# A change to a kernel

A Trainium2 kernel in raw Bass. Each change is traced through the code before it is run; then its result is given, and at the end why.

## The inputs

The reference program's inputs, by name, type and shape:

~~~text
x: float32 [8, 128, 512]
ctx_4096: float32 [8, 128, 512]
L0_ffn_weight: float32 [512, 512]
L0_ffn_bias: float32 [512]
L1_xattn_Wq: float32 [512, 4096]
L1_xattn_bq: float32 [4096]
L1_xattn_Wkv: float32 [512, 2048]
L1_xattn_bkv: float32 [2048]
L1_xattn_Wo: float32 [4096, 512]
L1_xattn_bo: float32 [512]
L1_ffn_W_base: float32 [512, 512]
L1_ffn_b_base: float32 [512]
L1_ffn_W_gate: float32 [8, 512]
L1_ffn_W_thr: float32 [512]
L1_ffn_b_thr: float32 [1]
L1_ffn_A_w: float32 [8, 16, 512]
L1_ffn_B_w: float32 [8, 512, 16]
L2_xattn_Wt: float32 [128, 128]
L2_xattn_Wp: float32 [128, 128]
L2_xattn_Wg: float32 [128, 128]
L2_xattn_Wz: float32 [128, 16]
L2_xattn_gn_w: float32 [128]
L2_xattn_gn_b: float32 [128]
L2_ffn_up: float32 [16, 32, 128]
L2_ffn_down: float32 [16, 128, 32]
L2_ffn_perm: int32 [512]
L3_xattn_Wq: float32 [4096, 512]
L3_xattn_Wk: float32 [1024, 512]
L3_xattn_Wv: float32 [1024, 512]
L3_xattn_Wd: float32 [512, 4096]
L3_ffn_w1: float32 [1376, 512]
L3_ffn_w2: float32 [1376, 512]
L3_ffn_w3: float32 [512, 1376]
~~~

## The kernel

This version passes the check below. Parts that the changes do not touch are left out, as marked.

~~~python
from contextlib import ExitStack
import numpy as np
import concourse.bass as bass
from concourse import mybir
ALU = mybir.AluOpType
ACT = mybir.ActivationFunctionType
AX = mybir.AxisListType
F32, F32R, I32 = mybir.dt.float32, mybir.dt.float32r, mybir.dt.int32
P = 128
D = 512
K_CH = D // P
N_BATCH = 8
# ... lines 13 to 31 left out
def product(pe, out, lhs, rhs, first=True, last=True):
    terms = [(a, b) for l, r in zip(lhs, rhs) for n, a in enumerate(l) for m, b in enumerate(r) if n + m < 2]
    for t, (a, b) in enumerate(terms):
        i = pe.matmul(out, a, b, start=first and t == 0, stop=last and t == len(terms) - 1)
# ... lines 36 to 67 left out
def dft_matrices():
# ... lines 69 to 87 left out
    voa, vob = c.copy(), s.copy()
    voa[L - 1] -= c.sum(0)
    vob[L - 1] -= s.sum(0)
    iodd = np.where(imag, s, c).T * (2.0 / (2 * L))
    mats = [qa, qb, va, vb, voa, vob, woa, wob, icorr, ieven, iodd]
# ... lines 93 to 114 left out
def block_scale(dve, v, absmax, inv, s_in, count):
    dve.wait_ge(s_in, 16 * count)
    dve.tensor_reduce(absmax[:], v[:], AX.X, ALU.max, apply_absolute_value=True)
# ... lines 118 to 124 left out
class SignedTiles:
# ... lines 126 to 128 left out
    def __init__(self, nc, stack, name, codes, first, total):
        self.src, self.dst = codes
        self.first, self.total = first, total
        sb = lambda n, shape, dt=F32: stack.enter_context(nc.sbuf_tensor(name + n, shape, dt))
        sem = lambda n: stack.enter_context(nc.semaphore(name + n))
# ... lines 134 to 144 left out
    def load(self, sp, n):
        if n < self.total:
            if n > 0:
                sp.wait_ge(self.s_sign, 15 * n)
            sp.dma_start(self.v[:], code_rows(self.src, self.first + n)).then_inc(self.s_in, 16)
    def store(self, sp, n):
        sp.wait_ge(self.s_coded, n + 1)
        sp.dma_start(code_rows(self.dst, self.first + n), self.u[:]).then_inc(self.s_out, 16)
# ... lines 153 to 183 left out
class SharedTiles:
# ... lines 185 to 187 left out
    def __init__(self, nc, stack, name, codes, first, total):
        self.src, self.dst = codes
        self.first, self.total = first, total
        sb = lambda n, shape: stack.enter_context(nc.sbuf_tensor(name + n, shape, F32))
        sem = lambda n: stack.enter_context(nc.semaphore(name + n))
# ... lines 193 to 203 left out
    def load(self, sp, n):
        if n < self.total:
            if n > 0:
                sp.wait_ge(self.s_sign, self.SIGNS * n)
            sp.dma_start(self.v[:], code_rows(self.src, self.first + n)).then_inc(self.s_in, 16)
    def store(self, sp, n):
        sp.wait_ge(self.s_coded, n + 1)
        sp.dma_start(code_rows(self.dst, self.first + n), self.u[:]).then_inc(self.s_out, 16)
# ... lines 212 to 228 left out
                act.wait_ge(self.s_step, at - self.PER + 1)
            act.activation(self.sign[:, at % self.PER], self.v[:], ACT.Sign, bias=self.shift[:, k:k + 1],
                           scale=self.shifts[k][0]).then_inc(self.s_sign, 1)
    def sums(self, pool, n, u):
        for k in range(self.PER * u, self.PER * (u + 1)):
            at = self.SIGNS * n + k
            sign = self.sign[:, at % self.PER]
            pool.wait_ge(self.s_sign, at + 1)
            pool.tensor_scalar(sign, sign, 0.5 * NF4_RISES[k], 0.0 if k else 0.5 * sum(NF4_RISES[:14]) - 1.0, ALU.mult, ALU.add)
            pool.drain()
            pool.tensor_tensor(self.u[:], self.u[:], sign, ALU.add).then_inc(self.s_step, 1)
            pool.drain()
        if u == self.UNITS - 2:
            pool.tensor_tensor(self.u[:], self.u[:], wide(self.absmax), ALU.mult).then_inc(self.s_coded, 1)
QUAD = 4
class QuadNorm:
    def __init__(self, sb, name):
        self.stats = sb(name + "_stats", [P, QUAD, 6])
        self.mv = sb(name + "_mean_var", [P, QUAD, 2])
        self.var, self.rstd, self.tmp = (sb(name + x, [P, QUAD]) for x in ("_var", "_rstd", "_tmp"))
    def rates(self, dve, xs):
        for j in range(QUAD):
            dve.bn_stats(self.stats[:, j], xs[j])
        dve.drain()
        self.rates_of_stats(dve)
    def rates_of_stats(self, dve):
        for j in range(QUAD):
            dve.bn_aggr(self.mv[:, j], self.stats[:, j])
        dve.drain()
        dve.tensor_scalar(self.var[:], self.mv[:, :, 1], EPS, None, ALU.add)
        dve.drain()
        inverse_root(dve, self.rstd[:], self.var[:], self.tmp[:])
    def apply(self, dve, out, x, j):
        return dve.tensor_scalar(out, x, self.mv[:, j, 0:1], self.rstd[:, j:j + 1], ALU.subtract, ALU.mult)
def in_order(*threads):
    due = {t: next(thread) for t, thread in enumerate(threads)}
    while due:
        t = min(due, key=lambda t: (due[t], t))
        at = next(threads[t], None)
        if at is None:
            del due[t]
        else:
            assert at >= due[t]
            due[t] = at
# ... lines 273 to 285 stand in the diff
        start, pitch = START[name]
        return start + pitch * (b % QUAD) + LATER * (b // QUAD)
    with ExitStack() as stack:
        sb = lambda name, shape, dt=F32: stack.enter_context(nc.sbuf_tensor("a_" + name, shape, dt))
        sem = lambda name: stack.enter_context(nc.semaphore("a_" + name))
        two = lambda name, shape, dt=F32: [sb(f"{name}{t}", shape, dt) for t in (0, 1)]
        dft = sb("dft", [P, 2, len(NAMES), P], F32R)
        w8 = sb("w8", [P, K_CH, D], F32R)
        bias8, ident, ones = sb("bias8", [P, D]), sb("ident", [P, P]), sb("ones", [P, P])
# ... lines 295 to 301 stand in the diff
        neg, wsum, wrec = sb("neg", [P, N_BATCH, 4]), sb("wsum", [P, 4]), sb("wrec", [P, N_BATCH, 4])
        top8, next8, ninth = sb("top8", [P, 4, 8]), sb("next8", [P, 4, 8]), sb("ninth", [P, 4, 8])
# ... lines 304 to 314 stand in the diff
        mat = lambda n: [dft[:, a, idx[n]] for a in (0, 1)]
        bank = lambda b, n: ps[:, QUAD * (b // QUAD) + n]
        two_banks = lambda b: ps[:, QUAD * (b // QUAD):QUAD * (b // QUAD) + 2]
        corr_bank = lambda b: bank(b, 2 + b % 2)
        x = lambda b: resid[:, b]
        slot = lambda t, b: t[b // QUAD][:, b % 2]
        halves = lambda t, b: [t[b // QUAD][:, b % 2, a] for a in (0, 1)]
        def spec(b):
            t, j = divmod(b, QUAD)
            return spec_early[:, K_CH * j:K_CH * (j + 1), D * t:D * (t + 1)] if j < 2 else spec_late[t][:, j - 2]
        wprod = lambda b, part: [cs[b // QUAD][:, part, a] for a in (0, 1)]
        xT = lambda b, a: xs[b // QUAD][:, b % 2, a].rearrange("p (c t) -> p c t", c=K_CH)
        four = lambda v: v.rearrange("p (c t) -> p c t", c=K_CH)
        chunk = lambda c: slice(c * P, (c + 1) * P)
        s_ident, s_dft_in, s_w8_in, s_bias = sem("ident"), sem("dft_in"), sem("w8_in"), sem("bias")
        s_x, s_ctx = [sem("x0"), sem("x1")], [sem(f"ctx{i}") for i in range(4)]
        s_dft_high, s_dft, s_wmax = sem("dft_high"), sem("dft"), sem("wmax")
        s_rates = [sem("rates0"), sem("rates1")]
        def ordered(**parts):
            return [(name, b) for _, b, _, name in sorted((at(b, part), b, i, name) for b in B for part, names in parts.items()
                                                          for i, name in enumerate(names.split()))]
        pe_s = Steps(sem("pe"), ordered(spec="va vb voa vob", q="q", corr="corr", wT="wT", we="we", wo="wo", out="out", xT="xT", y="y", xnT="xnT"))
        act_s = Steps(sem("act"), ordered(cs="cs", spec="va vb voa vob", xs="xn1 xs", prod="prod", top="exp", wT="wT", wesum="we", wosum="wo",
                                          xn2="xn2", xT="xT", xn3="xn3", xnT="xnT"))
        dve_s = Steps(sem("dve"), ordered(q="prod", top="neg mask", wT="wT", we="we", wo="wo", x1="x1", xT="xT", x2="x2", xnT="xnT"))
        pool_s = Steps(sem("pool"), ordered(cs="cs", xs="xs", prod="psum plow", even="even", wesum="we welow", wosum="wo wolow", xT="x1b"))
        steps = {"pe": pe_s, "act": act_s, "dve": dve_s, "pool": pool_s}
        def waits(eng, b, *names):
            for who, name in names:
                s = steps[who]
                eng.wait_ge(s.sem, s.value((name, b), 0))
        def rates_known(eng, b, n):
            eng.wait_ge(s_rates[b // QUAD], n)
        block = stack.enter_context(nc.Block())
        @block.sync
        def _(sp):
            def ctx(b):
                if b % QUAD >= 2:
                    waits(sp, b - 2, ("act", "cs"), ("pool", "cs"))
                sp.dma_start(ctx_in[b // QUAD][:, b % 2], w["ctx"][b]).then_inc(s_ctx[2 * (b // QUAD) + b % 2], 16)
            def xs_in(t):
                sp.dma_start(resid[:, QUAD * t:QUAD * t + QUAD], w["x"][QUAD * t:QUAD * t + QUAD].rearrange("b p d -> p b d")).then_inc(s_x[t], 16)
            ctx(0)
            sp.dma_start(raw_dft[:], w["dft"]).then_inc(s_dft_in, 16)
# ... lines 359 to 371 stand in the diff
                done = lambda i, name: pool_s.done(i, (name, b))
                yield at(b, "cs")
                waits(pool, b, ("act", "cs"))
                done(pool.tensor_tensor(halves(cs, b)[1], slot(ctx_in, b), halves(cs, b)[0], ALU.subtract), "cs")
                yield at(b, "xs")
                waits(pool, b, ("act", "xs"))
                done(pool.tensor_tensor(halves(xs, b)[1], slot(xn, b), halves(xs, b)[0], ALU.subtract), "xs")
                yield at(b, "prod")
                t = tq[b // QUAD]
                waits(pool, b, ("dve", "prod"))
                done(pool.tensor_tensor(t[:, 0], t[:, 0], t[:, 1], ALU.add), "psum")
                waits(pool, b, ("act", "prod"))
                done(pool.tensor_tensor(halves(prod, b)[1], t[:, 0], halves(prod, b)[0], ALU.subtract), "plow")
                yield at(b, "even")
                waits(pool, b, ("dve", "mask"))
                e = slot(e_lag, b)
                done(pool.tensor_tensor(e, e, wrec[:, b].unsqueeze(2).broadcast_to([P, 4, P]), ALU.mult), "even")
                for part, n in enumerate(("we", "wo")):
                    yield at(b, n + "sum")
                    t = tw[b // QUAD][:, part]
                    waits(pool, b, ("dve", n))
                    done(pool.tensor_tensor(t[:, 0], t[:, 0], t[:, 1], ALU.add), n)
                    waits(pool, b, ("act", n))
                    done(pool.tensor_tensor(wprod(b, part)[1], t[:, 0], wprod(b, part)[0], ALU.subtract), n + "low")
                yield at(b, "xT")
                if b == 0:
                    pool.wait_ge(s_bias, 16)
                waits(pool, b, ("act", "xn2"))
                done(pool.tensor_tensor(x(b), x(b), bias8[:], ALU.add), "x1b")
            in_order(*(chain(b) for b in B))
        @block.tensor
        def _(pe):
            def prepare():
                yield PREPARED["w8row"]
                pe.wait_ge(s_wmax, 1)
                pe.transpose(ps[0:1, 7, 0:P], wmax[:], ident[:]).then_inc(s_wmax, 1)
                yield PREPARED["w8all"]
                pe.wait_ge(s_wmax, 3)
                pe.matmul(ps[:, 7, 0:1], ones[0:1, :], wmax_all[0:1, :], start=True, stop=True).then_inc(s_wmax, 1)
            def chain(b):
                done = lambda i, name: pe_s.done(i, (name, b))
                first, j = b // QUAD * QUAD, b % QUAD
                def turn(out, src, *wanted):
                    waits(pe, b, *wanted)
                    for c in range(4):
                        i = pe.transpose(out[:, chunk(c)], src(c), ident[:])
                    return i
                yield at(b, "spec")
                if b == 0:
                    pe.wait_ge(s_ident, 16)
                    pe.wait_ge(s_dft, 1)
                if b == QUAD:
                    pe.wait_ge(s_wmax, 5)
                waits(pe, b, ("pool", "cs"))
                for n, name in enumerate(SPEC):
                    if j:
                        waits(pe, b - 1, ("act", name))
                    done(product(pe, bank(b, n), [mat(name)], [halves(cs, b)]), name)
                yield at(b, "q")
                waits(pe, b, ("pool", "xs"))
                if j == 0:
                    waits(pe, first + 3, ("act", "vob"))
                elif j == 1:
                    waits(pe, first, ("dve", "prod"))
                else:
                    waits(pe, b - 2, ("dve", "wo"))
                product(pe, bank(b, 0), [mat("qa")], [halves(xs, b)])
                done(product(pe, bank(b, 1), [mat("qb")], [halves(xs, b)]), "q")
                yield at(b, "corr")
                waits(pe, b, ("pool", "plow"))
                if j >= 2:
                    waits(pe, b - 2, ("dve", "x1"))
                for c in range(4):
                    i = product(pe, corr_bank(b)[:, chunk(c)], [[half[:, chunk(c)] for half in halves(prod, b)]], [mat("icorr")])
                done(i, "corr")
                yield at(b, "wT")
                done(turn(corr_bank(b), lambda c: slot(e_lag, b)[:, c], ("pool", "even"), ("act", "exp")), "wT")
                for part, n in enumerate(("we", "wo")):
                    yield at(b, n)
                    if n == "wo":
                        waits(pe, b, ("dve", "we"))
                    else:
                        waits(pe, b, ("dve", "wT"))
                        if j < 3:
                            waits(pe, b + 1, ("dve", "prod"))
                        else:
                            waits(pe, b - 1, ("dve", "wo"))
                    for m, name in enumerate((("qa", "qb"), ("woa", "wob"))[part]):
                        i = product(pe, bank(b, m), [mat(name)], [hi_lo(wT[b // QUAD])])
                    done(i, n)
                yield at(b, "out")
                waits(pe, b, ("pool", "wolow"))
                done(product(pe, corr_bank(b), [mat("ieven"), mat("iodd")], [wprod(b, 0), wprod(b, 1)]), "out")
                yield at(b, "xT")
                if j >= 2:
                    waits(pe, b - 2, ("dve", "xT"))
                done(turn(bank(b, b % 2), lambda c: slot(xn, b)[:, chunk(c)], ("act", "xn2")), "xT")
                yield at(b, "y")
                if b == 0:
                    pe.wait_ge(s_wmax, 5)
                waits(pe, b, ("dve", "xT"))
                if j >= 2:
                    waits(pe, b - 2, ("dve", "x2"))
                done(product(pe, bank(b, 2 + b % 2), [[xT(b, a)[:, c] for a in (0, 1)] for c in range(K_CH)], [[w8[:, c]] for c in range(K_CH)]), "y")
                yield at(b, "xnT")
                done(turn(bank(b, j), lambda c: slot(xn, b)[:, chunk(c)], ("act", "xn3")), "xnT")
            in_order(prepare(), *(chain(b) for b in B))
        @block.scalar
        def _(act):
            def prepare():
                yield PREPARED["dft"]
                act.wait_ge(s_dft_in, 16)
                act.copy(dft[:, 0], raw_dft[:]).then_inc(s_dft_high, 1)
            def chain(b):
                done = lambda i, name: act_s.done(i, (name, b))
                t, j = b // QUAD, b % QUAD
                def normalized(n):
                    rates_known(act, b, n)
                    return act.activation(slot(xn, b), x(b), ACT.Identity, bias=shift[t][:, j:j + 1], scale=norm[t].rstd[:, j:j + 1])
                yield at(b, "cs")
                act.wait_ge(s_ctx[2 * t + b % 2], 16 * (j // 2 + 1))
                if j >= 2:
# ... lines 494 to 501 stand in the diff
                yield at(b, "xs")
                if j >= 2:
                    waits(act, b - 2, ("pool", "xs"), ("pe", "q"))
                done(normalized(1), "xn1")
                waits(act, b, ("act", "xn1"))
                done(act.copy(halves(xs, b)[0], slot(xn, b)), "xs")
                yield at(b, "prod")
                waits(act, b, ("pool", "psum"))
                if j >= 2:
                    waits(act, b - 2, ("pe", "corr"))
                done(act.copy(halves(prod, b)[0], tq[t][:, 0]), "prod")
                yield at(b, "top")
                waits(act, b, ("dve", "neg"))
                if j >= 2:
                    waits(act, b - 2, ("pe", "wT"))
                for c in range(4):
                    i = act.activation(slot(e_lag, b)[:, c], corr_bank(b)[:, chunk(c)], ACT.Exp, bias=neg[:, b, c:c + 1])
                done(i, "exp")
                yield at(b, "wT")
                waits(act, b, ("pe", "wT"))
                if j:
                    waits(act, b - 1, ("pe", "wo"))
                done(act.copy(wT[t][:, 0], corr_bank(b)), "wT")
                for part, n in enumerate(("we", "wo")):
                    yield at(b, n + "sum")
                    waits(act, b, ("pool", n))
                    if j:
                        waits(act, b - 1, ("pe", "out"))
                    else:
                        waits(act, b + 3, ("pe", "vob"))
                    done(act.copy(wprod(b, part)[0], tw[t][:, part, 0]), n)
                yield at(b, "xn2")
                if j >= 2:
                    waits(act, b - 2, ("pe", "xT"))
                done(normalized(2), "xn2")
                yield at(b, "xT")
                waits(act, b, ("pe", "xT"))
                if j >= 2:
                    waits(act, b - 2, ("pe", "y"))
                done(act.copy(xT(b, 0), four(bank(b, b % 2))), "xT")
                yield at(b, "xn3")
                if j >= 2:
                    waits(act, b - 2, ("pe", "xnT"))
                done(normalized(3), "xn3")
                yield at(b, "xnT")
                waits(act, b, ("pe", "xnT"))
                done(act.copy(xnT[:, 0, :, b * P:(b + 1) * P], four(bank(b, j))), "xnT")
            in_order(prepare(), *(chain(b) for b in B))
        @block.vector
        def _(dve):
            def prepare():
                yield PREPARED["dft"]
                dve.memset(ones[:], 1.0)
                dve.memset(ninth[:], SENTINEL)
                dve.memset(cut[:], SENTINEL)
                dve.wait_ge(s_dft_high, 1)
                dve.tensor_tensor(dft[:, 1], raw_dft[:], dft[:, 0], ALU.subtract).then_inc(s_dft, 1)
                yield PREPARED["w8max"]
                dve.wait_ge(s_w8_in, 16)
                dve.tensor_reduce(wmax[:], raw_w8[:], AX.XY, ALU.max, apply_absolute_value=True).then_inc(s_wmax, 1)
                yield PREPARED["w8row"]
                dve.wait_ge(s_wmax, 2)
                dve.tensor_reduce(wmax_all[0:1, :], ps[0:1, 7, 0:P], AX.X, ALU.max).then_inc(s_wmax, 1)
                yield PREPARED["w8"]
                dve.wait_ge(s_wmax, 4)
                dve.tensor_scalar(w8_scale[:], ps[:, 7, 0:1], 1.0 / 127.0, None, ALU.mult)
                dve.drain()
                dve.reciprocal(w8_inv[:], w8_scale[:])
                dve.drain()
                ROUND = float(3 << 22)
                dve.tensor_scalar(raw_w8[:], raw_w8[:], w8_inv[:], ROUND, ALU.mult, ALU.add)
                dve.drain()
                dve.tensor_scalar(raw_w8[:], raw_w8[:], ROUND, 127.0, ALU.subtract, ALU.min)
                dve.drain()
                dve.tensor_scalar(w8[:], raw_w8[:], -127.0, None, ALU.max).then_inc(s_wmax, 1)
            def quad(t):
                n = norm[t]
                def rates():
                    n.rates_of_stats(dve)
                    dve.drain()
                    dve.scalar_tensor_tensor(shift[t][:], n.mv[:, :, 0], -1.0, n.rstd[:], ALU.mult, ALU.mult).then_inc(s_rates[t], 1)
                yield at(QUAD * t, "rates1")
                dve.wait_ge(s_x[t], 16)
                for j in Q:
                    dve.bn_stats(n.stats[:, j], x(QUAD * t + j))
                dve.drain()
                rates()
                for name, before in (("rates2", "xn1"), ("rates3", "xn2")):
                    yield at(QUAD * t, name)
                    waits(dve, QUAD * t + 3, ("act", before))
                    dve.drain()
                    rates()
            def chain(b):
                done = lambda i, name: dve_s.done(i, (name, b))
                t, j = b // QUAD, b % QUAD
                yield at(b, "q")
                waits(dve, b, ("pe", "q"), ("act", "vob"))
                if j:
                    waits(dve, b - 1, ("pool", "plow"))
                done(dve.tensor_tensor(tq[t][:], two_banks(b), spec(b)[:, 0:2], ALU.mult), "prod")
                yield at(b, "top")
                corr = lambda c: corr_bank(b)[:, chunk(c)]
                waits(dve, b, ("pe", "corr"))
                for c in range(4):
                    dve.max(top8[:, c], corr(c))
                dve.drain()
                dve.tensor_scalar(neg[:, b], top8[:, :, 0], -1.0, None, ALU.mult)
                for c in range(4):
                    i = dve.match_replace(cut[:, c, 0:P], top8[:, c], corr(c), TAKEN)
                done(i, "neg")
                dve.drain()
                for c in range(4):
# ... lines 614 to 624 left out
                dve.tensor_reduce(wsum[:], e, AX.X, ALU.add)
                dve.drain()
                done(dve.reciprocal(wrec[:, b], wsum[:]), "mask")
                yield at(b, "wT")
                waits(dve, b, ("act", "wT"))
                done(dve.tensor_tensor(wT[t][:, 1], corr_bank(b), wT[t][:, 0], ALU.subtract), "wT")
                for part, n in enumerate(("we", "wo")):
# ... lines 632 to 635 left out
                    done(dve.tensor_tensor(tw[t][:, part], two_banks(b), spec(b)[:, 2 * part:2 * part + 2], ALU.mult), n)
                yield at(b, "x1")
                waits(dve, b, ("pe", "out"), ("act", "xn1"))
                done(dve.tensor_tensor(x(b), corr_bank(b), x(b), ALU.add), "x1")
                dve.drain()
                dve.bn_stats(norm[t].stats[:, j], x(b))
                yield at(b, "xT")
                waits(dve, b, ("act", "xT"))
                done(dve.tensor_tensor(xT(b, 1), four(bank(b, b % 2)), xT(b, 0), ALU.subtract), "xT")
                yield at(b, "x2")
                waits(dve, b, ("pe", "y"), ("pool", "x1b"))
                done(dve.scalar_tensor_tensor(x(b), bank(b, 2 + b % 2), w8_scale[:], x(b), ALU.mult, ALU.add), "x2")
                dve.drain()
                dve.bn_stats(norm[t].stats[:, j], x(b))
                yield at(b, "xnT")
                waits(dve, b, ("act", "xnT"))
                done(dve.tensor_tensor(xnT[:, 1, :, b * P:(b + 1) * P], four(bank(b, j)), xnT[:, 0, :, b * P:(b + 1) * P], ALU.subtract), "xnT")
            in_order(prepare(), *(quad(t) for t in (0, 1)), *(chain(b) for b in B))
def grouped_attention(nc, tag, resid, xnT, ctxT, ctxT_dram, w, tables, codes, signed, shared):
# ... lines 655 to 657 left out
    units = n_groups * N_BATCH
# ... lines 659 to 664 left out
    with ExitStack() as stack:
        sb = lambda name, shape, dt=F32: stack.enter_context(nc.sbuf_tensor(tag + name, shape, dt))
        ps = lambda name, shape: stack.enter_context(nc.psum_tensor(tag + name, shape, F32))
        sem = lambda name: stack.enter_context(nc.semaphore(tag + name))
# ... lines 669 to 672 left out
        wo = sb("wo", [P, 2, 2, n_heads, D], F32R)
# ... lines 674 to 683 left out
        ident = sb("ident", [P, P])
# ... lines 685 to 696 left out
        ps_job = ps("ps_job", [P, 2, 512])
        ps_s = ps("ps_s", [P, 2, n_heads, P])
        ps_t = ps("ps_t", [P, n_heads, P])
        ps_v = ps("ps_v", [P, n_heads, P])
        ps_o = ps("ps_o", [P, 2, 512])
# ... lines 702 to 722 left out
        def weight_parts(n):
            g, at = divmod(n, PER)
            kind, j = WEIGHTS[at]
            whole = {"q": wq[:, :, j], "k": wk[:], "v": wv[:], "o": wo[:, g % 2, :, j]}[kind]
# ... lines 727 to 729 left out
        def next_weights_at(c):
            return c >= 0 and (c // HALF) % 2 == 0 and c < units - N_BATCH
        def next_output_at(c):
            return (c // HALF) % 2 == 1 and c < units - N_BATCH
# ... lines 734 to 743 left out
        def _(sp):
            def load(n):
                g, at = divmod(n, PER)
                kind, j = WEIGHTS[at]
                src = {"q": w["wq"][g, j], "k": w["wk"][g], "v": w["wv"][g], "o": w["wo"][g, j]}[kind]
# ... lines 749 to 761 left out
            for dst, src in ([(ident[:], w["ident"])]
# ... lines 763 to 787 left out
        def _(pool):
# ... lines 789 to 796 left out
            if biased:
                pool.wait_ge(s_const, 16 * n_const)
                for b in range(N_BATCH):
                    i = pool.tensor_tensor(resid[:, b], resid[:, b], bo, ALU.add)
                i.then_inc(s_xb, 1)
            for c in range(-HALF, units + 2):
                i = c % HALF
                if jobs_at(c) and rope:
# ... lines 805 to 807 left out
                    elif c > -HALF:
# ... lines 809 to 829 left out
        def _(pe):
            pairs = lambda t: [[t(a, kc) for a in (0, 1)] for kc in range(K_CH)]
            def bank_read(c, job):
# ... lines 833 to 836 left out
                elif rope:
# ... lines 838 to 840 left out
                elif (job, i) == ("q", 3):
                    pe.wait_ge(dve_kv, kv_before(c))
                elif c > -HALF:
                    pe.wait_ge(dve_q, c + HALF)
            pe.wait_ge(s_const, 16 * n_const)
            for c in range(-HALF, units + 2):
# ... lines 847 to 858 left out
                if valid(c, 1):
                    pe.wait_ge(dve_n, c)
                    for h in range(n_heads):
                        m = pe.transpose(ps_t[:, h], prob[:, (c - 1) % 2, h], ident[:])
                    m.then_inc(pe_t, 1)
                if jobs_at(c):
                    g = (c + HALF) // N_BATCH
                    pe.wait_ge(s_w, weight(g, "q", i) + 1)
                    bank_read(c, "q")
                    product(pe, ps_job[:, BANK_Q[i]], pairs(lambda a, kc: wq[:, a, i, kc]), pairs(lambda a, kc: xnT[:, a, kc, tok])).then_inc(pe_q, 1)
# ... lines 869 to 878 left out
                if valid(c, 2):
                    g = (c - 2) // N_BATCH
# ... lines 881 to 884 left out
                    product(pe, ps_o[:, c % 2], [[oT[:, a, h] for a in (0, 1)] for h in range(n_heads)],
                            [[wo[:, g % 2, a, h] for a in (0, 1)] for h in range(n_heads)]).then_inc(pe_o, 1)
# ... lines 887 to 892 left out
                if jobs_at(c) and i == 3:
                    pe.wait_ge(act_vt, c // HALF + 2)
                    for b in range(HALF):
                        m = pe.transpose(ps_job[:, BANK_V, b * P:(b + 1) * P], v_cols[:, b], ident[:])
                    m.then_inc(pe_vt, 1)
        four = lambda bank: ps_job[:, bank].rearrange("p (b t) -> p b t", b=HALF)
        def q_bias(c):
            at = n_heads * ((c + HALF) // N_BATCH) + c % HALF
            return bq[:, at:at + 1] if biased else None
        def k_bias(c):
            g = (c + HALF) // N_BATCH
            return bk[:, g:g + 1] if biased else None
        def v_bias(c):
            g = (c - 1) // N_BATCH
# ... lines 907 to 985 left out
        def _(dve):
# ... lines 987 to 1017 left out
            for c in range(-HALF, units + 2):
                i, nhalf = c % HALF, (c // HALF + 1) % 2
                rots = rots_before(c)
                if valid(c, 0):
                    dve.wait_ge(pe_s, c + 1)
                    if rope:
# ... lines 1024 to 1027 left out
                        dve.tensor_reduce(negmax[:, c % 2], prob[:, c % 2], AX.X, ALU.max, negate=True)
                    else:
                        dve.tensor_reduce(negmax[:, c % 2], ps_s[:, c % 2], AX.X, ALU.max, negate=True)
# ... lines 1031 to 1064 left out
                if valid(c, 2):
                    dve.wait_ge(pe_o, c - 1)
                    x_b = resid[:, (c - 2) % N_BATCH]
# ... lines 1068 to 1076 left out
def expert_group_and_permuted_ffn(nc, resid, xnT, w):
# ... lines 1078 to 1083 left out
    LATER = 52.0
    START = {"cs": (0, 0.5), "g": (3, 1.5), "t1": (9, 1.0), "low": (13, 1.4), "gates": (19, 0), "hT": (26, 0), "ffn": (27, 3.6),
             "norm2": (42, 0), "xs": (47, 1.3), "p": (51, 0.9), "grp": (55, 0), "y2": (58, 0.8), "x2": (58.2, 0.8), "norm3": (62, 0),
             "t3": (67, 1.0), "pick": (71, 2.0), "up": (80, 1.5), "down": (90.5, 6.0), "out": (112, 2.0), "norm4": (121, 0), "t4": (126, 1.0)}
    PREPARED = {"wg": -2, "wm": -1, "wp": 0, "wl": 6, "wB": 6.5, "up": 7, "tables": 7.5, "wb": 14, "down": 24}
    SPLIT = [n for n in PREPARED if n != "tables"]
    def at(t, name, j=0):
        start, pitch = START[name]
        return start + pitch * j + LATER * t
    with ExitStack() as stack:
        sb = lambda name, shape, dt=F32: stack.enter_context(nc.sbuf_tensor("c_" + name, shape, dt))
        sem = lambda name: stack.enter_context(nc.semaphore("c_" + name))
        two = lambda name, shape, dt=F32: [sb(f"{name}{t}", shape, dt) for t in (0, 1)]
# ... lines 1097 to 1103 left out
        group_ones, ident = sb("group_ones", [P, P]), sb("ident", [P, P])
# ... lines 1105 to 1107 left out
        ctx_in = two("ctx_in", [P, QUAD, D])
        cs = two("cs", [P, 2, QUAD, D], F32R)
        acts = cs
        xn = two("xn", [P, 2, D])
        act_f = ctx_in
        gmax, den, weights, wsum, wzero = (two(n, [P, QUAD, m]) for n, m in
                                           (("gmax", 1), ("den", 2), ("weights", E), ("wsum", 1), ("wzero", 1)))
        z = two("z", [P, QUAD, GATES])
        row, grp = two("row", [P, QUAD, 3]), two("grp", [P, QUAD, 3])
        ystats, ymv = two("ystats", [P, QUAD, 6]), two("ymv", [P, QUAD, 2])
        gvar, grstd, gtmp, g_a, g_b = (two(n, [P, QUAD]) for n in ("gvar", "grstd", "gtmp", "g_a", "g_b"))
        norm = [QuadNorm(sb, f"norm{t}") for t in (0, 1)]
        ps = stack.enter_context(nc.psum_tensor("c_ps", [P, 8, 512], F32))
# ... lines 1121 to 1133 left out
        s_ctx = [sem(f"ctx{t}") for t in (0, 1)]
        low_cols, up_cols = K_CH * NL, 4 * P
        flat = lambda v: v if len(v.shape) == 2 else v.rearrange("p k n -> p (k n)")
        sources = {"wg": (wg, small[:, 2], s_small, 11), "wm": (wm, ps[:, 0, 0:P], s_wm, 0), "wp": (wp, small[:, 3], s_small, 11),
# ... lines 1138 to 1152 left out
        dve_s = [Steps(sem(f"dve{t}"), [("xn1", 0), ("xn1", 1)] + of("y") + turned_order("xn1", "t1")[2:] + [("z", 0), ("hw", 0), ("hT", 0)]
                       + of("x1", "xn2", "p") + [("row", 0), ("grp", 0), ("affine", 0)]
                       + of("x2") + turned_order("xn3", "t3") + of("pick", "yT", "x3") + turned_order("xn4", "t4")) for t in (0, 1)]
        pool_s = [Steps(sem(f"pool{t}"), of("cs", "xb") + [(n, j) for j in J for n in ("xs", "xc")] + [("acts", h) for h in H]) for t in (0, 1)]
        steps = {"pe": pe_s, "act": act_s, "dve": dve_s, "pool": pool_s}
        def waits(eng, t, *names):
            for who, name, j in names:
                s = steps[who][t]
                eng.wait_ge(s.sem, s.value((name, j), 0))
# ... lines 1162 to 1164 left out
        high_low = [[xnT[:, a, :, QUAD * P * t:QUAD * P * (t + 1)] for a in (0, 1)] for t in (0, 1)]
        xT = lambda t, a, j: high_low[t][a][:, :, j * P:(j + 1) * P]
# ... lines 1167 to 1169 left out
        bank = lambda t, n: ps[:, QUAD * t + n]
        banks = lambda t: ps[:, QUAD * t:QUAD * (t + 1)]
        block = stack.enter_context(nc.Block())
        @block.sync
        def _(sp):
# ... lines 1175 to 1180 left out
            sp.dma_start(ctx_in[0][:], w["ctx"][0:QUAD].rearrange("b p d -> p b d")).then_inc(s_ctx[0], 16)
            for dst, src in ((ident, w["ident"]), (group_ones, w["group_ones"]), (gn_w, w["gn_w"]), (gn_b, w["gn_b"]),
# ... lines 1183 to 1195 left out
            sp.dma_start(ctx_in[1][:], w["ctx"][QUAD:2 * QUAD].rearrange("b p d -> p b d")).then_inc(s_ctx[1], 16)
# ... lines 1197 to 1223 left out
        def _(pe):
            pe.wait_ge(s_small, 16 * 11)
            pe.matmul(ps[:, 0, 0:P], small[:, 0], small[:, 1], start=True, stop=True).then_inc(s_wm, 1)
            def thread(t):
                done = pe_s[t].done
                def turn(name, made, *before):
                    for j in J:
                        yield at(t, name, j)
                        waits(pe, t, ("dve", made, j), *before)
                        for c in range(4):
                            i = pe.transpose(bank(t, j)[:, chunk(c)], xn[t][:, j % 2, chunk(c)], ident[:])
# ... lines 1235 to 1249 left out
                for j in J:
# ... lines 1251 to 1254 left out
                    done(product(pe, bank(t, j)[:, 0:NL], [[xT(t, a, j)[:, c] for a in (0, 1)] for c in range(K_CH)],
# ... lines 1256 to 1259 left out
                for j in J:
                    i = pe.transpose(bank(t, 0)[:, chunk(j)], hw[t][:, j], ident[:])
                done(i, ("hT", 0))
                for j in J:
# ... lines 1264 to 1266 left out
                    product(pe, bank(t, (j + 1) % 4), [[xT(t, a, j)[:, c] for a in (0, 1)] for c in range(K_CH)],
                            [hi_lo(wb, c) for c in range(K_CH)], last=False)
                    waits(pe, t, ("dve", "hT", 0))
                    done(product(pe, bank(t, (j + 1) % 4), [hi_lo(hT[t], j)], [hi_lo(wB)], first=False), ("ffn", j))
# ... lines 1271 to 1282 left out
                yield from turn("t3", "xn3")
# ... lines 1284 to 1309 left out
                for j in J:
# ... lines 1311 to 1313 left out
                    done(product(pe, bank(t, j), [[xT(t, a, j)[:, c] for a in (0, 1)] for c in range(4)], [[pickT[:, c]] for c in range(4)]), ("out", j))
# ... lines 1315 to 1317 left out
        def _(act):
            def prepare():
                for name in SPLIT:
                    yield PREPARED[name]
# ... lines 1322 to 1324 left out
            def thread(t):
                done = act_s[t].done
                def turned(name):
                    for j in J:
                        yield at(t, name, j)
                        waits(act, t, ("pe", name, j))
                        done(act.copy(xT(t, 0, j), four(bank(t, j))), (name, j))
# ... lines 1332 to 1351 left out
                for j in J:
                    yield at(t, "xs", j)
                    waits(act, t, ("dve", "xn2", j))
                    done(act.copy(xs(t, 0, j), xn[t][:, j % 2]), ("xs", j))
                for j in J:
                    yield at(t, "x2", j)
# ... lines 1358 to 1393 left out
        def _(dve):
# ... lines 1395 to 1405 left out
            def prepare():
                for name in PREPARED:
                    yield PREPARED[name]
# ... lines 1409 to 1414 left out
            def thread(t):
# ... lines 1416 to 1418 left out
                def low(name, j):
                    waits(dve, t, ("act", name, j))
                    done(dve.tensor_tensor(xT(t, 1, j), four(bank(t, j)), xT(t, 0, j), ALU.subtract), (name, j))
# ... lines 1422 to 1451 left out
                dve.tensor_reduce(gmax[t][:], ps_low[:, :, E * R:E * R + E], AX.X, ALU.max)
# ... lines 1453 to 1456 left out
                dve.tensor_reduce(den[t][:, :, 0:1], z[t][:, :, 0:E], AX.X, ALU.add)
# ... lines 1458 to 1467 left out
                dve.tensor_reduce(wsum[t][:], weights[t][:], AX.X, ALU.add)
# ... lines 1469 to 1482 left out
                for j in J:
                    yield at(t, "ffn", j)
                    waits(dve, t, ("pe", "ffn", j), ("pool", "xb", j))
                    done(dve.tensor_tensor(x[t][j], bank(t, (j + 1) % 4), x[t][j], ALU.add), ("x1", j))
# ... lines 1487 to 1489 left out
                apply("xn2", 0)
                apply("xn2", 1)
                for j in (2, 3):
                    yield at(t, "xs", j)
                    waits(dve, t, ("act", "xs", j - 2), ("pool", "xs", j - 2))
                    apply("xn2", j)
# ... lines 1496 to 1524 left out
                for j in J:
                    yield at(t, "x2", j)
                    waits(dve, t, ("act", "yn", j), ("pool", "xc", j))
                    done(dve.tensor_tensor(x[t][j], bank(t, j), x[t][j], ALU.add), ("x2", j))
# ... lines 1529 to 1531 left out
                yield from turned("xn3", "t3", 0)
# ... lines 1533 to 1549 left out
def swiglu(nc, resid, xnT, scratch, ident_dram, out, codes, signed, shared):
# ... lines 1551 to 1568 left out
    jobs = sorted([(token_at(b), "x", b) for b in range(N_BATCH)] + [(weight_at(n), "w", n) for n in range(2 * NH)]
                  + [(rest_at(c), "rest", c) for c in range(NH)])
    turn_index = {(kind, n): i for i, (_, kind, n) in enumerate(jobs)}
    with ExitStack() as stack:
        sb = lambda name, shape, dt=F32: stack.enter_context(nc.sbuf_tensor("e_" + name, shape, dt))
        sem = lambda name: stack.enter_context(nc.semaphore("e_" + name))
# ... lines 1575 to 1578 left out
        ident = sb("ident", [P, P])
        norm = [QuadNorm(sb, f"norm{t}") for t in (0, 1)]
        ps = stack.enter_context(nc.psum_tensor("e_ps", [P, 8, 512], F32))
# ... lines 1582 to 1593 left out
        def views(kind, n, part):
            bank = ps[:, 2 * PAIRS + turn_index[kind, n] % TURNS]
            if kind == "x":
                return xnT[:, part, :, n * P:(n + 1) * P], bank.rearrange("p (c t) -> p c t", c=K_CH)
            if kind == "w":
                r = rows[n // 2]
                return w12[:, n // 2 % RING, n % 2, part, :, 0:r], bank.rearrange("p (q h) -> p q h", q=4)[:, :, 0:r]
            return w3[0:rows[n], part, n], bank[0:rows[n]]
# ... lines 1602 to 1608 left out
        def _(sp):
            sp.dma_start(ident[:], ident_dram).then_inc(s_id, 16)
# ... lines 1611 to 1640 left out
            for b in range(N_BATCH):
                sp.wait_ge(s_x, b + 1)
                sp.dma_start(out[b], resid[:, b]).then_inc(s_out, 16)
            sp.wait_ge(s_out, 16 * N_BATCH)
# ... lines 1645 to 1650 left out
        def _(pe):
            def turns():
                for t, (at, kind, n) in enumerate(jobs):
# ... lines 1654 to 1664 left out
                    for q in range(4):
                        if kind == "x":
                            i = pe.transpose(bank[:, q], xn(n)[:, q * P:(q + 1) * P], ident[:])
                        elif kind == "w":
                            r = rows[n // 2]
                            i = pe.transpose(bank[:, q], nat[0:r, slot % SLOTS, q * P:(q + 1) * P], ident[0:r, 0:r])
                        else:
                            i = pe.transpose(bank[:, q * P:(q + 1) * P], nat[:, slot % SLOTS, q * P:q * P + rows[n]], ident[:])
                    i.then_inc(s_turn, 1)
            def gates():
                for k, (c, half) in enumerate(order):
# ... lines 1676 to 1680 left out
                    for m in (0, 1):
                        i = product(pe, ps[0:r, 2 * pair(c, half) + m], [[w12[:, c % RING, m, a, kc, 0:r] for a in (0, 1)] for kc in range(K_CH)],
                                    [[xnT[:, a, kc, TOK * half:TOK * (half + 1)] for a in (0, 1)] for kc in range(K_CH)])
                    i.then_inc(s_pair, 1)
            def downs():
                for b in range(N_BATCH):
# ... lines 1687 to 1693 left out
                    product(pe, ps[:, b % (2 * PAIRS)], [[hs[0:rows[c], a, c, half, j * P:(j + 1) * P] for a in (0, 1)] for c in range(NH)],
# ... lines 1695 to 1697 left out
        def _(act):
            def turns():
                for t, (at, kind, n) in enumerate(jobs):
# ... lines 1701 to 1704 left out
                    if kind == "rest" and n == 0:
                        act.wait_ge(s_turn, 1 + max(turn_index["x", b] for b in range(N_BATCH)))
# ... lines 1707 to 1710 left out
            def hidden():
                for k, (c, half) in enumerate(order):
# ... lines 1713 to 1717 left out
                    act.activation(silu_g[0:r, k % 2], ps[0:r, 2 * pair(c, half)], ACT.Silu).then_inc(s_silu, 1)
# ... lines 1719 to 1733 left out
        def _(dve):
# ... lines 1735 to 1750 left out
            def hidden():
                for k, (c, half) in enumerate(order):
# ... lines 1753 to 1757 left out
                    dve.tensor_tensor(hid[0:r, k % 2], ps[0:r, 2 * pair(c, half) + 1], silu_g[0:r, k % 2], ALU.mult).then_inc(s_hid, 1)
# ... lines 1759 to 1774 left out
            def results():
                for b in range(N_BATCH):
                    yield REST + 0.9 * NH + DOWN * (b + 1)
                    dve.wait_ge(s_down, b + 1)
                    dve.tensor_tensor(resid[:, b], ps[:, b % (2 * PAIRS)], resid[:, b], ALU.add).then_inc(s_x, 1)
            in_order(norms(), turns(), hidden(), signed_tiles(), shared_tiles(), results())
def four_layers(nc, w, out):
    scratch = nc.dram_tensor("dequantized", w["quantized"].shape, F32, kind="Internal").ap()
    codes = (w["quantized"], scratch)
    with ExitStack() as stack:
        resid = stack.enter_context(nc.sbuf_tensor("resid", [P, N_BATCH, D], F32))
        with nc.sbuf_tensor("spec_early", [P, 2 * K_CH, N_BATCH * P], F32) as spec_early:
            pass
        xnT = stack.enter_context(nc.sbuf_tensor("xnT", [P, 2, K_CH, N_BATCH * P], F32R))
        correlation_and_quantized_ffn(nc, resid, spec_early, xnT, w["layer0"])
        with nc.sbuf_tensor("ctxT", [P, 2, K_CH, N_BATCH * P], F32R) as ctxT:
            grouped_attention(nc, "b_", resid, xnT, ctxT, w["ctxT"], w["gqa1"], None, codes, (0, 13), (13, 8))
        expert_group_and_permuted_ffn(nc, resid, xnT, w["layer12"])
        with nc.sbuf_tensor("ctxT_again", [P, 2, K_CH, N_BATCH * P], F32R) as ctxT:
            grouped_attention(nc, "d_", resid, xnT, ctxT, w["ctxT"], w["gqa3"], w["tables3"], codes, None, (21, 6))
        w3 = scratch[2 * HIDDEN:3 * HIDDEN].rearrange("a b -> (a b)").rearrange("(d h) -> d h", d=D)
        swiglu(nc, resid, xnT, (scratch[0:HIDDEN], scratch[HIDDEN:2 * HIDDEN], w3), w["ident"], out, codes, (27, 3), (30, 3))
def kernel(**inputs):
# ... lines 1798 to 1800 left out
    tokens = N_BATCH * P
# ... lines 1802 to 1808 left out
    constants = {
        "ident": np.eye(P, dtype=np.float32),
        "dft": dft_matrices(),
        "iota": np.arange(D, dtype=np.float32)[None],
        "iota_col": np.arange(D, dtype=np.float32).reshape(K_CH, P).T,
        "group_ones": np.kron(np.eye(8, dtype=np.float32), np.ones((16, 16), np.float32)),
        "cosT": np.concatenate([cos, cos], 0),
        "sinT": np.concatenate([sin, -sin], 0),
        "mask": np.where(np.tril(np.ones((P, P), bool)), 0.0, -1e30).astype(np.float32),
# ... lines 1818 to 1820 left out
    arrays = {
        **constants,
        "x": I["x"], "ctx": I["ctx_4096"],
        "ctxT": I["ctx_4096"].reshape(tokens, K_CH, P).transpose(2, 1, 0),
        "w8": chunks(I["L0_ffn_weight"].T), "bias8": I["L0_ffn_bias"][None],
# ... lines 1826 to 1849 left out
    out = nc.dram_tensor("out_0_dram", (N_BATCH, P, D), F32, kind="ExternalOutput").ap()
    pick = lambda *names: {n.rstrip("13"): d[n] for n in names}
    four_layers(nc, {
        "ident": d["ident"], "ctxT": d["ctxT"], "layer0": d, "layer12": d,
        "gqa1": pick("wq1", "wk1", "wv1", "wo1", "bq1", "bk1", "bv1", "bo1", "ident"),
        "gqa3": pick("wq3", "wk3", "wv3", "wo3", "ident"),
# ... lines 1856 to 1860 left out
~~~

## The check

Each version is built for the chip and then run in the instruction-level simulator with its race detector on. The run must end, and the outputs must be finite and agree with the reference within bounds. A version can fail by a data race, a semaphore race, a deadlock, NaN or inf, wrong values, a read of memory that it has not written, or a refusal by the build. The simulator fills memory that was never written with NaN and refuses most reads of bytes that still belong to an earlier tile.

## Change 1, to the kernel above

~~~diff
--- before.py
+++ after.py
@@ -273,13 +273,13 @@
 def correlation_and_quantized_ffn(nc, resid, spec_early, xnT, w):
     NAMES = ["qa", "qb", "va", "vb", "voa", "vob", "woa", "wob", "icorr", "ieven", "iodd"]
     SPEC = ("va", "vb", "voa", "vob")
-    LATER, PITCH = 52.0, 12.0
+    LATER, PITCH = 13.0, 26.0
     START = {"cs": (0.0, 3.2), "spec": (1.8, 3.2), "rates1": (0.0, 0), "xs": (7.0, PITCH), "q": (15.0, PITCH), "prod": (18.0, PITCH),
              "corr": (21.4, PITCH), "top": (22.8, PITCH), "mask": (27.5, PITCH), "even": (29.3, PITCH), "wT": (30.8, PITCH),
              "we": (32.7, PITCH), "wesum": (35.7, PITCH), "wo": (35.8, PITCH), "wosum": (38.6, PITCH), "out": (42.1, PITCH),
-             "x1": (43.7, PITCH), "rates2": (80.6, 0), "xn2": (84.0, 1.2), "xT": (84.7, 1.2), "y": (87.0, 2.2), "x2": (89.5, 2.2),
-             "rates3": (98.0, 0), "xn3": (101.5, 1.2), "xnT": (102.2, 1.2)}
-    PREPARED = {"dft": -4.0, "w8max": 6.0, "w8row": 6.1, "w8all": 6.2, "w8": 6.3}
+             "x1": (43.7, PITCH), "rates2": (122.6, 0), "xn2": (126.0, 1.2), "xT": (126.7, 1.2), "y": (129.0, 2.2), "x2": (131.5, 2.2),
+             "rates3": (140.0, 0), "xn3": (143.5, 1.2), "xnT": (144.2, 1.2)}
+    PREPARED = {"dft": -4.0, "w8max": 16.6, "w8row": 16.7, "w8all": 16.8, "w8": 16.9}
     Q = range(QUAD)
     B = range(N_BATCH)
     def at(b, name):
@@ -295,7 +295,7 @@
         wmax, wmax_all, w8_scale, w8_inv = sb("wmax", [P, 1]), sb("wmax_all", [P, 1]), sb("w8_scale", [P, 1]), sb("w8_inv", [P, 1])
         ctx_in, xn = two("ctx_in", [P, 2, D]), two("xn", [P, 2, D])
         cs, xs = two("cs", [P, 2, 2, D], F32R), two("xs", [P, 2, 2, D], F32R)
-        tq, tw = two("tq", [P, 2, D]), two("tw", [P, 2, 2, D])
+        tq = two("tq", [P, 2, D])
         prod = two("prod", [P, 2, 2, D], F32R)
         e_lag = two("e_lag", [P, 2, 4, P])
         wT = two("wT", [P, 2, D], F32R)
@@ -304,11 +304,11 @@
         cut, cut2 = sb("cut", [P, 4, P + 8]), sb("cut2", [P, 4, P + 8])
         norm = [QuadNorm(sb, f"norm{t}") for t in (0, 1)]
         shift = two("shift", [P, QUAD])
-        spec0 = sb("spec_late0", [P, 2, 4, D])
+        spec_late = two("spec_late", [P, 2, 4, D])
         with ExitStack() as once:
             raw_dft = once.enter_context(nc.sbuf_tensor("a_raw_dft", [P, len(NAMES), P], F32))
             raw_w8 = once.enter_context(nc.sbuf_tensor("a_raw_w8", [P, K_CH, D], F32))
-        spec_late = [spec0, sb("spec_late1", [P, 2, 4, D])]
+        tw = two("tw", [P, 2, 2, D])
         ps = stack.enter_context(nc.psum_tensor("a_ps", [P, 8, 512], F32))
         TAKEN, SENTINEL = -3.0e38, -2.0e38
         idx = {n: i for i, n in enumerate(NAMES)}
@@ -359,13 +359,15 @@
             xs_in(0)
             ctx(1)
             sp.dma_start(ident[:], w["ident"]).then_inc(s_ident, 16)
+            ctx(QUAD)
+            xs_in(1)
+            sp.dma_start(raw_w8[:], w["w8"]).then_inc(s_w8_in, 16)
+            ctx(QUAD + 1)
             ctx(2)
-            sp.dma_start(raw_w8[:], w["w8"]).then_inc(s_w8_in, 16)
             ctx(3)
             sp.dma_start(bias8[:], w["bias8"].broadcast_to([P, D])).then_inc(s_bias, 16)
-            xs_in(1)
-            for b in range(QUAD, N_BATCH):
-                ctx(b)
+            ctx(QUAD + 2)
+            ctx(QUAD + 3)
         @block.gpsimd
         def _(pool):
             def chain(b):
@@ -494,8 +496,6 @@
                     waits(act, b - 2, ("pe", "vob"))
                 done(act.copy(halves(cs, b)[0], slot(ctx_in, b)), "cs")
                 yield at(b, "spec")
-                if b == QUAD + 2:
-                    act.wait_ge(s_wmax, 5)
                 for n, name in enumerate(SPEC):
                     waits(act, b, ("pe", name))
                     done(act.copy(spec(b)[:, n], bank(b, n)), name)
~~~

### Trace

1. Hunks in order.
- Hunk 1: `LATER` 52 to 13, `PITCH` 12 to 26. `rates2` and all later phases move, and the `PREPARED` w8 steps move from 6.0..6.3 to 16.6..16.9. This alters instruction order on every queue built with `in_order` (PE, ACT, DVE and Pool).
- Hunk 2: `tw` leaves its early allocation place.
- Hunk 3: both `spec_late` tiles are allocated before the `once` scope, and `tw` after it, over the bytes of `raw_dft` and `raw_w8`.
- Hunk 4: the SP loads are reordered: ctx(4), xs_in(1), raw_w8, ctx(5), ctx(2), ctx(3), bias8, ctx(6), ctx(7).
- Hunk 5: ACT loses `act.wait_ge(s_wmax, 5)` at spec of b = 6.

2. Does the timetable still keep each generator monotone, as `assert at >= due[t]` demands? For b = 3: spec 11.4, xs 85, q 93, we 110.7, out 120.1, x1 121.7, xn2 129.6, xT 130.3, y 135.6, x2 138.1, xn3 147.1. For b = 0: x1 43.7, xn2 126, y 129, x2 131.5, xn3 143.5. The quad thread goes 0, 122.6, 140, and x1 of j = 3 at 121.7 comes before rates2. DVE `prepare` goes -4, 16.6, 16.7, 16.9. All of them rise, so this assert does not fire.

3. Space: `tw` holds 2 × 8192 = 16384 bytes per partition, and one `spec_late` tile holds 2·4·512·4 = 16384. One moved out of the reused region and the other moved in, so the total is unchanged.

4. Who reads the bytes under `tw`? `raw_dft` takes 5632 bytes and `raw_w8` takes 8192, together 13824. `tw[0]` covers offsets 0..8191 and `tw[1]` covers 8192..16383. The first writer of `tw[0]` is DVE at `we` of b = 0 (32.7), and of `tw[1]` DVE at `we` of b = 4 (45.7). The last read of `raw_w8` is DVE's `tensor_scalar(w8[:], raw_w8[:], -127.0, ...)` at 16.9. ACT's read of `raw_dft` is ordered before DVE by `dve.wait_ge(s_dft_high, 1)`. Pool and ACT touch `tw` only after ("dve", n). The reads come well before the new writes on one queue, with explicit drains (`dve.drain()`, as in `top` of b = 0 at 22.8) in between. The wait removed from ACT guarded `spec_late[1]` against `raw_w8`, and that overlap is gone, so its removal agrees with hunk 3.

5. SP order: ctx(4) and ctx(5) have b % QUAD < 2 and need no wait. ctx(2) waits for cs of b = 0 from ACT and Pool, ctx(3) for b = 1. ctx(6) waits for cs of b = 4, which, behind ACT's spec copies of b = 3, needs only `s_ctx[2]` at 16, already loaded. ctx(7) is alike with b = 5. No cycle arises on SP from these.

6. PE under the new times. Its threads are `prepare` (16.7, 16.8) and eight chains. Spec of b = 0..3 falls at 1.8, 5.0, 8.2, 11.4. Spec of b = 4 is 1.8 + 3.2·0 + 13 = 14.8. The first q is at 15.0. `in_order` always resumes the smallest due time, so b = 4 is emitted at 14.8, before `prepare` passes 16.7.

7. What does PE issue at 14.8? `if b == QUAD: pe.wait_ge(s_wmax, 5)`. This line lies between hunks 4 and 5 and is unchanged. In the old table it stood at 53.8, after the w8 steps at 6.1 and 6.2.

8. Who raises `s_wmax` to 5?
- Value 1: DVE's `tensor_reduce(wmax...)` at 16.6.
- Value 2: PE's `pe.transpose(ps[0:1, 7, 0:P], wmax[:], ident[:]).then_inc(s_wmax, 1)` at 16.7.
- Value 3: DVE, after `dve.wait_ge(s_wmax, 2)`.
- Value 4: PE's matmul with `ones` at 16.8.
- Value 5: DVE's final `tensor_scalar`.

Increments 2 and 4 sit on the PE queue behind PE's own wait for 5. Could PE pass the wait? The Trainium skill's TensorE page allows only a pull-ahead of weight loads; MATMULs stay in program order, so the transpose cannot get around the blocked stream.

9. State at the stop: DVE reaches the w8max step at 16.6 and raises `s_wmax` to 1, if nothing earlier holds it. DVE's q of b = 0 at 15.0 precedes that: `waits(dve, b, ("pe", "q"), ...)`. PE's q of b = 0 at 15.0 is also behind PE's wait at 14.8. So DVE halts at 15.0, before w8max, and `s_wmax` stays at 0. The cycle therefore holds twice over: PE waits for 5, DVE waits for PE's q.

10. Would the rest be sound if that wait stood elsewhere? At `we` for j < 3 PE executes `waits(pe, b + 1, ("dve", "prod"))`. For b = 0 this stands at 32.7. DVE's prod of b = 1 is due at 15 + 26 = 41 and needs PE's q of b = 1, due on PE at 41.0, behind the wait at 32.7. With PITCH 12 it was 27.0, ahead of 32.7. This is a second certain cycle, independent of the first, and it recurs for b = 1, 2 and in the second quad.

11. Can a race or an unwritten read come first? Before 14.8 the queues hold the spec work of b = 0..3, cs, xn1 and rates. Each PE spec bank waits for ACT's copy of b - 1 (`if j: waits(pe, b - 1, ("act", name))`). ACT's writes go to `spec_early`, on whose bytes `xnT` is written only at 144.2 and later, and `spec_late[0]`, which is plain private space, as before. cs of b = 4 at 13.0 reads `ctx_in[1]` after `s_ctx[2]`, and rates1 of quad 1 waits for `s_x[1]`. No unordered pair shows. Bank 7 is bank(4, 3), whose first spec write stands behind the blocked wait.

12. Weighing: the allocation swap and the removed ACT wait hold together, but the new timetable puts PE's wait for `s_wmax` 5 (14.8) ahead of PE's own increments (16.7, 16.8), and `we` of b ahead of q of b + 1. The first is met on every schedule and the second stands behind it. The forecast is a deadlock early in the first layer.

Verdict before the run: it deadlocks (chance of passing: 2 in 100).

### Result

The version deadlocked.

~~~text
DeadlockException: Deadlock detected!
simulate(): machine quiescent with 27 timeline(s) still parked — deadlock:
  core 0 I-1347: parked on SemWait { wait: SyncWait { sync_type: semaphore, id: 115, ant_name: Some("a_pe"), wait_mode: sem_ge_imm, wait_value: Some(21), wait_reg: None }, receive_overhead_ns: 11 }
  core 0 I-306: parked on SemWait { wait: SyncWait { sync_type: semaphore, id: 112, ant_name: Some("a_wmax"), wait_mode: sem_ge_imm, wait_value: Some(5), wait_reg: None }, receive_overhead_ns: 12 }
  core 0 I-72: parked on SemWait { wait: SyncWait { sync_type: semaphore, id: 116, ant_name: Some("a_act"), wait_mode: sem_ge_imm, wait_value: Some(28), wait_reg: None }, receive_overhead_ns: 0 }
[cut]
~~~

## Trying a fix

Steps 7 to 10 found it: I-306 is PE's `a_wmax` 5; I-1347 is DVE's `a_pe` 21, q of b = 0. Preparation must precede 14.8, as bank 7 is shared; `q` must wait for the preceding `wo`, `we` for no later batch.

~~~diff
--- before.py
+++ after.py
@@ -280,5 +280,5 @@
              "x1": (43.7, PITCH), "rates2": (122.6, 0), "xn2": (126.0, 1.2), "xT": (126.7, 1.2), "y": (129.0, 2.2), "x2": (131.5, 2.2),
              "rates3": (140.0, 0), "xn3": (143.5, 1.2), "xnT": (144.2, 1.2)}
-    PREPARED = {"dft": -4.0, "w8max": 16.6, "w8row": 16.7, "w8all": 16.8, "w8": 16.9}
+    PREPARED = {"dft": -4.0, "w8max": 13.4, "w8row": 13.5, "w8all": 13.6, "w8": 13.7}
     Q = range(QUAD)
     B = range(N_BATCH)
@@ -434,8 +434,6 @@
                 if j == 0:
                     waits(pe, first + 3, ("act", "vob"))
-                elif j == 1:
-                    waits(pe, first, ("dve", "prod"))
                 else:
-                    waits(pe, b - 2, ("dve", "wo"))
+                    waits(pe, b - 1, ("dve", "wo"))
                 product(pe, bank(b, 0), [mat("qa")], [halves(xs, b)])
                 done(product(pe, bank(b, 1), [mat("qb")], [halves(xs, b)]), "q")
@@ -455,8 +453,4 @@
                     else:
                         waits(pe, b, ("dve", "wT"))
-                        if j < 3:
-                            waits(pe, b + 1, ("dve", "prod"))
-                        else:
-                            waits(pe, b - 1, ("dve", "wo"))
                     for m, name in enumerate((("qa", "qb"), ("woa", "wob"))[part]):
                         i = product(pe, bank(b, m), [mat(name)], [hi_lo(wT[b // QUAD])])
~~~

PE's increments at 13.5 and 13.6 now precede its wait at 14.8, and DVE reaches 13.4 needing only loads. DVE's `wo` at 35.8 precedes the next `q` at 41.0, so banks 0 and 1 pass through q, we, wo in turn; DVE's `wT` step already implies its `prod`. Space and counts are unchanged. The main risk is the left-out DVE waits at `we` and `wo`, which likely look only backwards, so a pass is expected. Chance of passing: 87 in 100.

The patched version deadlocked.

~~~text
DeadlockException: Deadlock detected!
simulate(): machine quiescent with 44 timeline(s) still parked — deadlock:
  core 0 I-1224: parked on SemWait { wait: SyncWait { sync_type: semaphore, id: 115, ant_name: Some("a_pe"), wait_mode: sem_ge_imm, wait_value: Some(95), wait_reg: None }, receive_overhead_ns: 8 }
  core 0 I-1226: parked on DeviceAcquire { device: Engine { engine: Activation, component: WAIT_STAGE }, role: OTHER, parts: DeviceParts { mask: 65535, mode: 0 } }
  core 0 I-1228: parked on DeviceAcquire { device: Engine { engine: Activation, component: WAIT_STAGE }, role: OTHER, parts: DeviceParts { mask: 65535, mode: 0 } }
  core 0 I-1230: parked on DeviceAcquire { device: Engine { engine: Activation, component: WAIT_STAGE }, role: OTHER, parts: DeviceParts { mask: 65535, mode: 0 } }
[cut]
~~~

### A second try, on top of the first

The first fault is gone; one that it hid now shows. I-1224 waits for `a_pe` 95, and its neighbours fill Activation's wait stage; the rest is cut. Counting PE's steps by time, 93 is xT of b = 7 (143.3), 94 xnT of b = 0 and 95 y of b = 5, both at 144.2, the lower b first. ACT's xT of b = 7 waits for y of b = 5. PE issues xnT of b = 0 before that y, and it waits for ACT's xn3 at 143.5, behind ACT's 143.3. `LATER` 13 set this off: xT, with pitch 1.2, overtakes the y of b - 2 that it needs, harmless at 52. xT must follow that y in both quads: pitch 2.2 for xn2 and xT does it while keeping `LATER`.

~~~diff
--- before.py
+++ after.py
@@ -278,5 +278,5 @@
              "corr": (21.4, PITCH), "top": (22.8, PITCH), "mask": (27.5, PITCH), "even": (29.3, PITCH), "wT": (30.8, PITCH),
              "we": (32.7, PITCH), "wesum": (35.7, PITCH), "wo": (35.8, PITCH), "wosum": (38.6, PITCH), "out": (42.1, PITCH),
-             "x1": (43.7, PITCH), "rates2": (122.6, 0), "xn2": (126.0, 1.2), "xT": (126.7, 1.2), "y": (129.0, 2.2), "x2": (131.5, 2.2),
+             "x1": (43.7, PITCH), "rates2": (122.6, 0), "xn2": (126.0, 2.2), "xT": (126.7, 2.2), "y": (129.0, 2.2), "x2": (131.5, 2.2),
              "rates3": (140.0, 0), "xn3": (143.5, 1.2), "xnT": (144.2, 1.2)}
     PREPARED = {"dft": -4.0, "w8max": 13.4, "w8row": 13.5, "w8all": 13.6, "w8": 13.7}
~~~

xT of j = 3 moves to 133.3, after y of j = 1 at 131.2; for quad 1, 146.3 follows 144.2. The last xn2 at 132.6 still precedes rates3 at 140, and y of j = 3 at 135.6 follows its xT. Every printed wait then looks to an earlier time, or to an earlier stage at the same time, so no cycle remains among them. No tile or semaphore count changes. What is left is a race in left-out DVE lines. Chance of passing: 88 in 100.

The patched version passed the check.

The run confirms the patched version as a whole (not on a chip); neither the `q` and `we` hunk nor the earlier w8 steps was tested alone. The patch cures the faults and keeps `LATER`, `PITCH` and the allocation swap; it gives up issuing xT of j = 3 ahead of y of j = 1. The first try's "needing only loads" is false: DVE first waits for ACT at `s_dft_high`. The second try's "in both quads" is stricter than the fault asks: in the run before it ACT got past xT of b = 3 and stopped only at b = 7. Both tries rest on left-out DVE lines, those at `we` and `wo` among them.

## Why change 1 failed

Two rules decide the case. An engine that waits in its own stream for a count that its later instructions must raise never gets past that wait. The code gives the order of issue, and the Trainium skill's TensorE page says that matmuls start and complete in program order, so PE would block on a chip too.

The second rule: a wait for a step that the table places later is safe only while the producer's engine meets, up to and including that step, nothing that depends on the waiting engine's later work.

Before the change, `LATER` 52 put spec of b = 4 at 53.8, well behind the w8 steps at 6.0 to 6.3, and kept every xnT of the first quad ahead of the second quad's xT. The change moved that spec to 14.8 and, in `PREPARED`, the w8 steps to 16.6 and later. `PITCH` 12 put q of b + 1 ahead of `we` of b.

The trace in hindsight. The forecast of a deadlock was right, and steps 6 to 9 decided it. Step 10's second cycle is real in the code but was not run alone: the first wait hid it, and the first try mended both together. The trace missed a third cycle. Step 2 lists xT of b = 3 at 130.3 but not y of b = 1 at 131.2, for which ACT's xT waits, so the same pair 13 later in the second quad was not set against the first quad's xnT. Step 5 rightly finds no cycle on SP, but its "alike" for ctx(7) is false: cs of b = 5 needs more than its load. It is ACT's step 28, at 16.2, behind ACT's spec copies of b = 4, and I-72, printed in the first message, is SP's wait for it.

To carry over. When a timetable constant that orders instructions is changed, recompute for each engine the place of every wait against the increments that same engine must issue for it, including hand-written waits such as `s_wmax`, waits on a later batch element, and waits for a step that the table places later, with whatever the new table now puts in between.
